# FFN activation path: rounding and residual of the intermediate tiles move to new engines under a separate `round_inter` stage, with the FFN schedule rewritten around it

A Trainium2 kernel in raw Bass, reviewed for correctness before it was run.

## The reference

~~~python
import numpy as np
import jax
import jax.numpy as jnp
def _softmax(x, axis=-1):
    return jax.nn.softmax(x, axis=axis)
def _gelu(x):
    return jax.nn.gelu(x, approximate=True)
def _silu(x):
    return jax.nn.silu(x)
def _sigmoid(x):
    return jax.nn.sigmoid(x)
def _layernorm(x, axis=-1, eps=1e-05):
    m = jnp.mean(x, axis=axis, keepdims=True)
    v = jnp.var(x, axis=axis, keepdims=True)
    return (x - m) / jnp.sqrt(v + eps)
def _scatter_add(tgt, idx, src, axis=0):
    return tgt.at[idx].add(src)
def _segment_sum(src, seg, n):
    return jax.ops.segment_sum(src, seg, n)
kernel_name = 'mk_xattn_ffn_d1_seqx_r4_129f37'
def setup_inputs(seed: int=0):
    np.random.seed(seed)
    _w = jnp.asarray
    def _rec_inputs():
        import jax
        import jax.numpy as jnp
        _rk = jax.random.key(seed)
        x = 7.22e-05 + 1 * jax.random.normal(jax.random.fold_in(_rk, 1), (4, 512, 512), jnp.float32)
        _lenS = 512 - jax.random.randint(jax.random.fold_in(_rk, 7), (4,), 0, max(1, 512 // 4) + 1, jnp.int32)
        _lenS2 = 512 - jax.random.randint(jax.random.fold_in(_rk, 8), (4,), 0, max(1, 512 // 4) + 1, jnp.int32)
        _ctx_1024P = jax.random.normal(jax.random.fold_in(_rk, 11), (4, 16, 256), jnp.float32)
        _ctx_1024c = jax.random.dirichlet(jax.random.fold_in(_rk, 511), 0.3 * jnp.ones((16,), jnp.float32), (4, 512))
        _ctx_1024t = jnp.einsum('bsk,bkd->bsd', _ctx_1024c, _ctx_1024P)
        _ctx_1024t = _ctx_1024t * jax.lax.rsqrt(jnp.mean(jnp.square(_ctx_1024t)) + 1e-12) * 0.953939
        ctx_1024 = 2.81802e-05 + 1.00001 * (_ctx_1024t + 0.3 * jax.random.normal(jax.random.fold_in(_rk, 611), (4, 512, 256), jnp.float32))
        return (x, ctx_1024)
    x, ctx_1024 = _rec_inputs()
    def _L0_xattn_setup():
        import jax, jax.numpy as jnp
        import numpy as np
        key = jax.random.key(seed)
        ks = jax.random.split(key, 6)
        B, L, N, C, D = (8, 128, 512, 256, 128)
        return {'teacher_logits': jax.random.normal(ks[0], (B, L, N), dtype=jnp.float32), 'teacher_features': jax.random.normal(ks[1], (B, N, C), dtype=jnp.float32), 'Wq': jax.random.normal(ks[2], (D, C), dtype=jnp.float32) * (1.0 / np.sqrt(C)), 'bq': jnp.zeros((D,), dtype=jnp.float32), 'Wk': jax.random.normal(ks[3], (D, C), dtype=jnp.float32) * (1.0 / np.sqrt(C)), 'bk': jnp.zeros((D,), dtype=jnp.float32)}
    _L0_xattn_all = _L0_xattn_setup()
    _L0_xattn_in = {k: v for k, v in _L0_xattn_all.items() if k in ('Wq', 'bq', 'Wk', 'bk')}
    del _L0_xattn_all
    def _L0_ffn_setup():
        import jax, jax.numpy as jnp
        import numpy as np
        HIDDEN = 512
        INTER = 2048
        COMPRESSION = 128.9
        def _n_ctrl(out_size, in_size):
            return max(16, int(out_size * in_size / COMPRESSION))
        def _catmull_rom_grid(n_ctrl, n_samples):
            t = np.linspace(0.0, n_ctrl - 1.0, n_samples, dtype=np.float64)
            i = np.clip(np.floor(t).astype(np.int64), 0, n_ctrl - 2)
            f = (t - i).astype(np.float32)
            idx = np.stack([np.clip(i + k, 0, n_ctrl - 1) for k in (-1, 0, 1, 2)], axis=0)
            return (jnp.asarray(idx.astype(np.int32)), jnp.asarray(f))
        def spline_reconstruct(control_points, out_size, in_size):
            n = out_size * in_size
            idx, f = _catmull_rom_grid(control_points.shape[0], n)
            p0, p1, p2, p3 = (control_points[idx[0]], control_points[idx[1]], control_points[idx[2]], control_points[idx[3]])
            f2 = f * f
            f3 = f2 * f
            w = 0.5 * (2.0 * p1 + (p2 - p0) * f + (2.0 * p0 - 5.0 * p1 + 4.0 * p2 - p3) * f2 + (3.0 * p1 - p0 - 3.0 * p2 + p3) * f3)
            return w.reshape(out_size, in_size)
        key = jax.random.key(seed)
        k0, k1, k2, k3 = jax.random.split(key, 4)
        hidden_states = jax.random.normal(k0, (4, 512, HIDDEN), dtype=jnp.float32)
        gate_cp = jax.random.normal(k1, (_n_ctrl(INTER, HIDDEN),), dtype=jnp.float32) * 0.02
        up_cp = jax.random.normal(k2, (_n_ctrl(INTER, HIDDEN),), dtype=jnp.float32) * 0.02
        down_cp = jax.random.normal(k3, (_n_ctrl(HIDDEN, INTER),), dtype=jnp.float32) * 0.02
        return {'hidden_states': hidden_states, 'gate_cp': gate_cp, 'up_cp': up_cp, 'down_cp': down_cp}
    _L0_ffn_all = _L0_ffn_setup()
    _L0_ffn_in = {k: v for k, v in _L0_ffn_all.items() if k in ('gate_cp', 'up_cp', 'down_cp')}
    del _L0_ffn_all
    return {'x': x, 'ctx_1024': ctx_1024, 'L0_xattn_Wq': _L0_xattn_in['Wq'], 'L0_xattn_bq': _L0_xattn_in['bq'], 'L0_xattn_Wk': _L0_xattn_in['Wk'], 'L0_xattn_bk': _L0_xattn_in['bk'], 'L0_ffn_gate_cp': _L0_ffn_in['gate_cp'], 'L0_ffn_up_cp': _L0_ffn_in['up_cp'], 'L0_ffn_down_cp': _L0_ffn_in['down_cp']}
def reference(x, ctx_1024, L0_xattn_Wq, L0_xattn_bq, L0_xattn_Wk, L0_xattn_bk, L0_ffn_gate_cp, L0_ffn_up_cp, L0_ffn_down_cp):
    import jax
    import jax.numpy as jnp
    def _L0_xattn_ref(teacher_logits, teacher_features, Wq, bq, Wk, bk):
        import jax, jax.numpy as jnp
        import numpy as np
        query = jnp.einsum('bnc,dc->bnd', teacher_features, Wq) + bq
        key = jnp.einsum('bnc,dc->bnd', teacher_features, Wk) + bk
        energy = jnp.einsum('bnd,bmd->bnm', query, key)
        attention = jax.nn.softmax(energy, axis=-1)
        x_m = jnp.einsum('bln,bmn->blm', teacher_logits, attention)
        return x_m
    def _L0_ffn_ref(hidden_states, gate_cp, up_cp, down_cp):
        import jax, jax.numpy as jnp
        import numpy as np
        HIDDEN = 512
        INTER = 2048
        COMPRESSION = 128.9
        def _n_ctrl(out_size, in_size):
            return max(16, int(out_size * in_size / COMPRESSION))
        def _catmull_rom_grid(n_ctrl, n_samples):
            t = np.linspace(0.0, n_ctrl - 1.0, n_samples, dtype=np.float64)
            i = np.clip(np.floor(t).astype(np.int64), 0, n_ctrl - 2)
            f = (t - i).astype(np.float32)
            idx = np.stack([np.clip(i + k, 0, n_ctrl - 1) for k in (-1, 0, 1, 2)], axis=0)
            return (jnp.asarray(idx.astype(np.int32)), jnp.asarray(f))
        def spline_reconstruct(control_points, out_size, in_size):
            n = out_size * in_size
            idx, f = _catmull_rom_grid(control_points.shape[0], n)
            p0, p1, p2, p3 = (control_points[idx[0]], control_points[idx[1]], control_points[idx[2]], control_points[idx[3]])
            f2 = f * f
            f3 = f2 * f
            w = 0.5 * (2.0 * p1 + (p2 - p0) * f + (2.0 * p0 - 5.0 * p1 + 4.0 * p2 - p3) * f2 + (3.0 * p1 - p0 - 3.0 * p2 + p3) * f3)
            return w.reshape(out_size, in_size)
        gate_w = spline_reconstruct(gate_cp, INTER, HIDDEN)
        up_w = spline_reconstruct(up_cp, INTER, HIDDEN)
        down_w = spline_reconstruct(down_cp, HIDDEN, INTER)
        gate = jnp.einsum('bsh,ih->bsi', hidden_states, gate_w)
        up = jnp.einsum('bsh,ih->bsi', hidden_states, up_w)
        inter = jax.nn.silu(gate) * up
        return jnp.einsum('bsi,hi->bsh', inter, down_w)
    x = x + _L0_xattn_ref(_layernorm(x, axis=-1), ctx_1024, L0_xattn_Wq, L0_xattn_bq, L0_xattn_Wk, L0_xattn_bk)
    x = x + _L0_ffn_ref(_layernorm(x, axis=-1), L0_ffn_gate_cp, L0_ffn_up_cp, L0_ffn_down_cp)
    return x
_drawn_inputs = setup_inputs
def setup_inputs(seed=0):
    import zlib
    import numpy as np
    out = dict(_drawn_inputs(seed))
    spreads = {'L0_xattn_bq': (0.0, 0.1), 'L0_xattn_bk': (0.0, 0.1)}
    factors = {}
    for name, (base, spread) in spreads.items():
        noise = np.random.default_rng([zlib.crc32(name.encode()), seed]).standard_normal(out[name].shape)
        drawn = base * np.exp(spread * noise) if base else spread * noise
        out[name] = jnp.asarray(drawn.astype(out[name].dtype))
    for name, factor in factors.items():
        out[name] = (out[name] * factor).astype(out[name].dtype)
    return out
~~~

## The kernel before

This version passed the check below.

Parts that the change does not touch are left out, as marked.

~~~python
import numpy as np
import concourse.bass as bass
from concourse import mybir
from contextlib import ExitStack
BF16 = mybir.dt.np(mybir.dt.bfloat16)
B, TOK, HID, CTX, DK, INTER = 4, 512, 512, 256, 128, 2048
NCTRL = int(INTER * HID / 128.9)
STEP = (NCTRL - 1) / (INTER * HID - 1)
PERIOD = 1 / STEP
P = 128
NT = HID // P
CLS = 4
MT = INTER // P
G_NODES = 4 * CLS + 1
G_FN = 2 * G_NODES
G_K = 3 * G_FN
WIN = 4
D_NODES = 16
D_FN = 2 * D_NODES
D_CELLS = WIN * (D_NODES - 1)
LAG = 3
CHUNKS = 3 * 4
HALF = 64
WIDTH = PERIOD / 4
S2, S3 = 256.0, 2048.0
EPS = 1e-5
# ... lines 27 to 70 left out
def constants():
# ... lines 72 to 78 left out
    c["g_basis"] = np.tile(u.transpose(1, 0, 2)[:, :, None], (1, 1, 3, 1)).reshape(P, CLS * G_K).astype(np.float32)
# ... lines 80 to 97 left out
    c["g_pick"] = np.tile(pick.reshape(32, CLS * 2 * P), (4, 1)).astype(BF16)
# ... lines 99 to 120 left out
    c["d_spread"] = np.tile(spread.reshape(HALF, INTER), (2, 1)).astype(BF16)
# ... lines 122 to 125 left out
def xattn_spline_ffn_kernel(nc: bass.Bass, d, out: bass.AP):
    f32, f32r, bf16, fp16 = mybir.dt.float32, mybir.dt.float32r, mybir.dt.bfloat16, mybir.dt.float16
    ALU, ACT, AX = mybir.AluOpType, mybir.ActivationFunctionType, mybir.AxisListType
    ctx = ExitStack()
    with ctx:
        def sb(name, shape, dt, stack=ctx):
            return stack.enter_context(nc.sbuf_tensor(name, shape, dt))
        def sem(name):
            return ctx.enter_context(nc.semaphore(name))
# ... lines 135 to 182 left out
        d_r = sb("d_r", [P, MT, HID], f32r)
        ih = sb("ih", [P, MT, TOK], f32r)
        xres = sb("xres", [P, NT, HID], f32)
        inter = sb("inter", [P, 3, TOK], f32)
        il = sb("il", [P, 2, TOK], f32r)
        zd = sb("zd", [P, WIN, TOK], f32r)
        zg = zd[0:G_K, WIN - 1, :]
# ... lines 190 to 212 left out
        bank = [ctx.enter_context(nc.psum_tensor(f"bank{n}", [P, 512], f32)) for n in range(8)]
# ... lines 214 to 216 left out
        names = """wqk_in bqk_in ident_in basis_in ctx_in x_in xt_in win_in r_in node_in upnode_in dnode_in dbasis_in knot_in
# ... lines 218 to 222 left out
            stats2 mv2_done ve2_done rstd2_done xn2_done xn2T_mm xn2t_copied xn2r_done
            x1_kept zg_mm zg_hi zg_done g_mm u_mm silu_done mult_done ih_done il_done zd_mm zd_hi zd_done
            out_mm out_added"""
        s = {n: sem(n) for n in names.split()}
# ... lines 227 to 307 left out
            st.xm(0, 3)
            st.residual(10)
            for t in range(2, 4):
                st.add_xm(0, t)
            st.spread(12)
            st.stack_parts(7)
            st.spread(13)
            for r in range(11, 13):
                st.residual(r)
            st.tap_products(11)
            st.tap_sums(9)
            st.stack_parts(8)
            st.spread(14)
            st.tap_sums(10)
            st.stack_parts(9)
            for r in range(13, 15):
                st.residual(r)
            st.tap_sums(11)
            st.residual(15)
            st.spread(15)
            st.residual(16)
            st.spread(16)
            st.cast_t(0, 0)
            st.norm_t(0, 0)
            st.spread(17)
            for k in range(10, 12):
                st.stack_parts(k)
            for r in range(17, 20):
                st.residual(r)
            for r in range(18, 21):
                st.spread(r)
            for r in range(20, 22):
                st.residual(r)
            st.cast_t(0, 1)
            st.down_factors()
            st.norm_t(0, 1)
            st.cast_t(0, 2)
            st.spread(21)
            for t in range(2, 4):
                st.norm_t(0, t)
            st.cast_t(0, 3)
            st.spread(22)
            st.residual(22)
            st.spread(23)
            st.residual(23)
        def ffn(st, b, a=None):
            st.project(b)
            for m in range(2):
                st.activate(b, m)
            if a is not None:
                st.qk(a)
            st.gate_up(b, 0)
            st.activate(b, 2)
            for m in range(1, 3):
                st.gate_up(b, m)
            st.activate(b, 3)
            st.gate_up(b, 3)
            st.activate(b, 4)
            st.down_basis(b, 0)
            st.gate_up(b, 4)
            st.down_basis(b, 1)
            st.activate(b, 5)
            st.gate_up(b, 5)
            st.activate(b, 6)
            st.down_basis(b, 2)
            st.down_split(b, 0)
            st.activate(b, 7)
            st.gate_up(b, 6)
            st.down_basis(b, 3)
            st.gate_up(b, 7)
            st.down_basis(b, 4)
            st.gate_up(b, 8)
            st.down_basis(b, 5)
            for m in range(8, 10):
                st.activate(b, m)
            st.gate_up(b, 9)
            st.activate(b, 10)
            st.down_basis(b, 6)
            st.gate_up(b, 10)
            st.down_basis(b, 7)
            st.gate_up(b, 11)
            st.down_basis(b, 8)
            st.down_split(b, 1)
            for m in range(11, 13):
                st.activate(b, m)
            st.gate_up(b, 12)
            for m in range(13, 15):
                st.activate(b, m)
            st.down_basis(b, 9)
            st.gate_up(b, 13)
            st.down_split(b, 2)
            st.down_basis(b, 10)
            st.gate_up(b, 14)
            st.down_basis(b, 11)
            st.gate_up(b, 15)
            st.activate(b, 15)
            st.down_basis(b, 12)
            if a is not None:
                st.split_x(a)
                st.softmax(a, 0)
                st.energy(a, 0)
            st.down_basis(b, 13)
            if a is not None:
                st.softmax(a, 1)
                st.energy(a, 1)
            st.down(b, 0, range(MT - LAG))
            for m in range(14, 16):
                st.down_basis(b, m)
            if a is not None:
                st.energy(a, 2)
            st.down_split(b, 3)
            if a is not None:
                st.energy(a, 3)
                st.softmax(a, 2)
            st.down(b, 0, range(MT - LAG, MT))
            if a is not None:
                st.softmax(a, 3)
            st.down(b, 1, range(MT))
            if a is not None:
                st.scale(a)
                st.split_prob(a, 0)
                for t in range(2):
                    st.prob_t(a, t)
                st.split_prob(a, 1)
            for t in range(2):
                st.down_tail(b, t)
            if a is not None:
                st.prob_t(a, 2)
                st.split_prob(a, 2)
                st.prob_t(a, 3)
                st.split_prob(a, 3)
                for t in range(3):
                    st.xm(a, t)
                st.stats(a)
                st.mean_shift(a)
                for t in range(2):
                    st.add_xm(a, t)
                st.xm(a, 3)
                for t in range(2, 4):
                    st.add_xm(a, t)
                st.cast_t(a, 0)
            st.down(b, 2, range(MT))
            st.down_tail(b, 2)
            if a is not None:
# ... lines 452 to 531 left out
        def _(act):
            class Stages:
                def constants():
                    pass
                def split_windows(a):
                    c = slice(a * HID, (a + 1) * HID)
                    act.wait_ge(s["win_in"], 6 * 16)
                    nc.scalar.activation(win_h[:, c], win[:, c], ACT.Copy).then_inc(s["win_hi"], 1)
                def qk(b):
                    for n in range(2):
                        act.wait_ge(s["qk_mm"], 2 * b + n + 1)
                        if n == 0:
                            act.wait_ge(s["bqk_in"], 2 * 16)
                            if not (isinstance(b, int) and b == 0):
                                act.wait_ge(s["x1_added"], NT * b)
                        nc.scalar.activation(qk_[:, n], abank[n][:], ACT.Identity, bias=bqk[:, n:n + 1]).then_inc(s["qk_done"], 1)
                def stats(b):
# ... lines 549 to 551 left out
                def softmax(b, t):
                    act.wait_ge(s["max_done"], NT * b + t + 1)
                    if t == 0 and not (isinstance(b, int) and b == 0):
                        act.wait_ge(s["zg_mm"], b)
                    nc.scalar.activation(prob[:, t], abank[t % 2][:], ACT.Exp, bias=nmax[:, t:t + 1],
                                         accum_out=rsum[:, t:t + 1]).then_inc(s["exp_done"], 1)
# ... lines 558 to 567 left out
                def split_prob(b, t):
                    act.wait_ge(s["pT_mm"], NT * b + t + 1)
                    nc.scalar.activation(ph[:, t], abank[t % 2][:], ACT.Copy).then_inc(s["ph_done"], 1)
                def split_x(b):
                    act.wait_ge(s["xt_in"], 16 * (b + 1))
                    if not (isinstance(b, int) and b == 0):
                        act.wait_ge(s["u_mm"], MT * b)
                    nc.scalar.activation(xh[:], xT[:], ACT.Copy).then_inc(s["xh_done"], 1)
                def tap_products(k):
                    pass
                def tap_sums(k):
                    c = chunk(k)
                    act.wait_ge(s["tap_sum"], k + 1)
                    if k >= 2:
                        act.wait_ge(s["stack_mm"], k - 1)
                    for n in range(c["low"]):
                        last = nc.scalar.activation(c["parts"][:, :, n].bitcast(f32r), c["val"], ACT.Copy)
                    last.then_inc(s["stack_hi"], 1)
                def stack_parts(k):
                    dst = chunk(k)["dst"]
                    act.wait_ge(s["stack_mm"], k + 1)
                    nc.scalar.activation(dst, bank[4 + k % 2][0:dst.shape[0], :], ACT.Copy).then_inc(s["stack_out"], 1)
                def jump_inputs():
                    act.wait_ge(s["knot_in"], 32)
                    nc.scalar.activation(knots[:, 2], knots[:, 2], ACT.Copy, scale=0.75).then_inc(s["jump_k2"], 1)
                def jumps():
                    for k in range(2):
                        act.wait_ge(s["jump_d"], k + 1)
                        nc.scalar.activation(jump[k], (ja, jb)[k], ACT.Copy).then_inc(s["jump_hi"], 1)
                def down_factors():
                    act.wait_ge(s["dbasis_in"], 16)
                    for k in (0, 1, 3):
                        last = nc.scalar.activation(d_u[:, :, k], basis_f[:], ACT.Copy)
                    last.then_inc(s["du_hi"], 1)
                def xm(b, t):
                    pass
                def add_xm(b, t):
                    act.wait_ge(s["xm_mm"], NT * b + t + 1)
                    if t == 0:
                        act.wait_ge(s["nmr_done"], b + 1)
                    if t >= 2:
                        act.wait_ge(s["x1_added"], NT * b + t - 1)
                    nc.scalar.activation(xm_[:, t % 2], abank[t % 2][:], ACT.Identity, bias=nmr1[:, t:t + 1],
                                         scale=rstd1[:, t:t + 1]).then_inc(s["xm_scaled"], 1)
                def cast_t(b, t):
                    act.wait_ge(s["xn2T_mm"], NT * b + t + 1)
                    nc.scalar.activation(xn2T[:, t], abank[t % 2][:], ACT.Copy).then_inc(s["xn2t_copied"], 1)
                def norm_t(b, t):
                    pass
                def project(b):
                    act.wait_ge(s["zg_mm"], b + 1)
                    if isinstance(b, int) and b == 0 or not isinstance(b, int):
                        act.wait_ge(s["res_done"], 2 * CLS + MT)
                    nc.scalar.activation(zg, zgbank[0:G_K, :], ACT.Copy).then_inc(s["zg_hi"], 1)
                def gate_up(b, m):
                    pass
                def activate(b, m):
                    act.wait_ge(s["g_mm"], MT * b + m + 1)
                    if m >= 3:
                        act.wait_ge(s["il_done"], MT * b + m - 2)
                    nc.scalar.activation(inter[:, m % 3], gbank[m % 2][:], ACT.Silu).then_inc(s["silu_done"], 1)
                def down_basis(b, m):
                    pass
                def down_split(b, w):
                    act.wait_ge(s["zd_mm"], MT * b + CLS * (w + 1))
                    nc.scalar.activation(zd[:, w], zdbank[w][:], ACT.Copy).then_inc(s["zd_hi"], 1)
                def down(b, t, tiles):
                    pass
                def down_tail(b, t):
                    pass
            qk_, xm_ = qk, xm
            program(act, Stages)
        @block.vector
        def _(dve):
            V = nc.vector
            class Stages:
                def constants():
                    V.memset(eps[:], EPS)
                    V.memset(ones[:], 1.0).then_inc(s["out_stored"], 1)
                    V.memset(neghalf[:], -0.5).then_inc(s["consts_set"], 1)
                def split_windows(a):
                    c = slice(a * HID, (a + 1) * HID)
                    dve.wait_ge(s["win_hi"], a + 1)
                    V.scalar_tensor_tensor(win_hl[:, c], win_h[:, c], g_winlow[:], win[:, c], ALU.mult, ALU.add).then_inc(s["win_split"], 1)
                def qk(b):
                    pass
                def stats(b):
                    dve.wait_ge(s["x_in"], 16 * (b + 1))
                    for t in range(NT):
                        last = V.bn_stats(bst1[:, t], x[:, t])
                    last.then_inc(s["stats1"], 1)
                    dve.wait_ge(s["consts_set"], 1)
                    dve.wait_ge(s["stats1"], b + 1)
                    for t in range(NT):
                        last = V.bn_aggr(mv1[:, t], bst1[:, t])
                    last.then_inc(s["mv1_done"], 1)
                def mean_shift(b):
                    dve.wait_ge(s["rstd1_done"], b + 1)
                    V.scalar_tensor_tensor(nmr1[:], mv1[:, :, 0], -1.0, rstd1[:], ALU.mult, ALU.mult).then_inc(s["nmr_done"], 1)
                def energy(b, t):
                    pass
                def softmax(b, t):
                    dve.wait_ge(s["energy_mm"], NT * b + t + 1)
                    V.tensor_reduce(nmax[:, t:t + 1], abank[t % 2][:], AX.X, ALU.max, negate=True).then_inc(s["max_done"], 1)
                def scale(b):
                    dve.wait_ge(s["exp_done"], NT * (b + 1))
                    V.reciprocal(rinv[:], rsum[:]).then_inc(s["rinv_done"], 1)
                    dve.wait_ge(s["rinv_done"], b + 1)
                    for t in range(NT):
# ... lines 677 to 697 left out
                def split_prob(b, t):
                    dve.wait_ge(s["ph_done"], NT * b + t + 1)
                    V.tensor_tensor(pl[:, t], abank[t % 2][:], ph[:, t].bitcast(f32), ALU.subtract).then_inc(s["pl_done"], 1)
                def split_x(b):
                    dve.wait_ge(s["xh_done"], b + 1)
                    V.tensor_tensor(xl[:], xT[:], xh[:].bitcast(f32), ALU.subtract).then_inc(s["xsplit_done"], 1)
                def tap_products(k):
                    pass
# ... lines 706 to 711 left out
                def stack_parts(k):
                    c = chunk(k)
                    dve.wait_ge(s["stack_hi"], k + 1)
                    V.tensor_tensor(c["parts"][:, :, c["low"]].bitcast(f32r), c["val"], c["parts"][:, :, 0], ALU.subtract).then_inc(s["stack_done"], 1)
                def jump_inputs():
                    pass
                def jumps():
                    dve.wait_ge(s["jump_sums"], 4)
                    V.scalar_tensor_tensor(ja, jb, 2.0, ja, ALU.mult, ALU.add).then_inc(s["jump_d"], 1)
                    V.scalar_tensor_tensor(knots[:, 0], knots[:, 1], -4.0, knots[:, 0], ALU.mult, ALU.add).then_inc(s["jump_c"], 1)
                    dve.wait_ge(s["jump_k2"], 1)
                    dve.wait_ge(s["jump_c"], 1)
                    dve.wait_ge(s["jump_d"], 1)
                    V.scalar_tensor_tensor(jb, knots[:, 0], S2 / S3, knots[:, 2], ALU.mult, ALU.add).then_inc(s["jump_d"], 1)
                    for k in range(2):
                        dve.wait_ge(s["jump_hi"], k + 1)
                        V.tensor_tensor(jump[k][HALF:P], (ja, jb)[k][HALF:P], jump[k][HALF:P], ALU.subtract).then_inc(s["jump_split"], 1)
                def down_factors():
                    dve.wait_ge(s["du_hi"], 1)
                    V.tensor_tensor(d_u[:, :, 2], basis_f[:], d_u[:, :, 0].bitcast(f32), ALU.subtract).then_inc(s["du_done"], 1)
                def xm(b, t):
                    pass
                def add_xm(b, t):
                    dve.wait_ge(s["xm_scaled"], NT * b + t + 1)
                    V.tensor_tensor(x[:, t], x[:, t], xm_[:, t % 2], ALU.add).then_inc(s["x1_added"], 1)
                    dve.wait_ge(s["x1_added"], NT * b + t + 1)
                    V.bn_stats(bst2[:, t], x[:, t]).then_inc(s["stats2"], 1)
                    dve.wait_ge(s["consts_set"], 1)
                    dve.wait_ge(s["stats2"], NT * b + t + 1)
                    V.bn_aggr(mv2[:, t], bst2[:, t]).then_inc(s["mv2_done"], 1)
                    if t:
                        normalise(b, t - 1)
                    if t == NT - 1:
                        normalise(b, t)
                def cast_t(b, t):
                    dve.wait_ge(s["xn2t_copied"], NT * b + t + 1)
                    V.tensor_copy(xn2r[:, t], xn2T[:, t]).then_inc(s["xn2r_done"], 1)
                def norm_t(b, t):
                    pass
                def project(b):
                    dve.wait_ge(s["zg_hi"], b + 1)
                    dve.wait_ge(s["basis_in"], 3 * 16)
                    V.scalar_tensor_tensor(zg, zg.bitcast(f32), g_low[:], zgbank[0:G_K, :], ALU.mult, ALU.add).then_inc(s["zg_done"], 1)
                def gate_up(b, m):
                    pass
                def activate(b, m):
                    dve.wait_ge(s["silu_done"], MT * b + m + 1)
                    dve.wait_ge(s["u_mm"], MT * b + m + 1)
                    V.tensor_tensor(inter[:, m % 3], inter[:, m % 3], ubank[m % 2][:], ALU.mult).then_inc(s["mult_done"], 1)
                    dve.wait_ge(s["mult_done"], MT * b + m + 1)
                    V.tensor_copy(ih[:, m], inter[:, m % 3]).then_inc(s["ih_done"], 1)
                def down_basis(b, m):
                    pass
                def down_split(b, w):
                    dve.wait_ge(s["zd_hi"], WIN * b + w + 1)
                    V.scalar_tensor_tensor(zd[:, w], zd[:, w].bitcast(f32), d_low[:], zdbank[w][:], ALU.mult, ALU.add).then_inc(s["zd_done"], 1)
                def down(b, t, tiles):
                    pass
                def down_tail(b, t):
                    dve.wait_ge(s["out_mm"], NT * b + t + 1)
                    dve.wait_ge(s["x1_kept"], b + 1)
                    V.tensor_tensor(xres[:, t], xres[:, t], obank[t][:], ALU.add).then_inc(s["out_added"], 1)
            def normalise(b, t):
                dve.wait_ge(s["rstd2_done"], NT * b + t + 1)
                V.tensor_scalar(xn2[:, t], x[:, t], mv2[:, t, 0:1], rstd2[:, t:t + 1], ALU.subtract, ALU.mult).then_inc(s["xn2_done"], 1)
            xm_ = xm
            program(dve, Stages)
        @block.gpsimd
        def _(pool):
            G = nc.gpsimd
            class Stages:
                def constants():
                    pass
                def split_windows(a):
                    pass
                def qk(b):
                    pass
                def stats(b):
                    pool.wait_ge(s["consts_set"], 1)
                    pool.wait_ge(s["mv1_done"], b + 1)
                    G.tensor_tensor(ve1[:], mv1[:, :, 1], eps[:], ALU.add).then_inc(s["ve1_done"], 1)
                    pool.wait_ge(s["ve1_done"], b + 1)
                    G.tensor_tensor(rstd1[:], ve1[:], neghalf[:], ALU.pow).then_inc(s["rstd1_done"], 1)
                def energy(b, t):
                    pass
                def softmax(b, t):
                    pass
                def mean_shift(b):
                    pass
                def scale(b):
                    pass
                def spread(r):
                    pass
                def residual(r):
                    pool.wait_ge(s["res_mul"], 2 * r + 2)
                    if r < 2 * CLS:
                        dst = gu_r[r // CLS][:, r % CLS]
                    else:
                        if r == 2 * CLS:
                            pool.wait_ge(s["tap_mul"], 8)
                        if r == 2 * CLS + 8:
                            pool.wait_ge(s["tap_mul"], CHUNKS)
                        if r == 2 * CLS + MT - 2:
                            pool.wait_ge(s["du_done"], 1)
                        dst = d_r[:, r - 2 * CLS]
                    G.tensor_tensor(dst, prod2[:, r % 2, 0], prod2[:, r % 2, 1], ALU.add).then_inc(s["res_done"], 1)
                def prob_t(b, t):
                    pass
                def split_prob(b, t):
                    pass
                def split_x(b):
                    pass
                def tap_products(k):
                    c = chunk(k)
                    if k in (0, 4, 8):
                        need, count = {0: ("node_in", 32), 4: ("upnode_in", 16), 8: ("dnode_in", 32)}[k]
                        pool.wait_ge(s[need], count)
                    if k >= 2:
                        pool.wait_ge(s["tap_sum"], k - 1)
                    G.tensor_tensor(c["prod"].rearrange("p (n v t) -> p n v t", v=2, t=4), c["coef"], c["points"], ALU.mult).then_inc(s["tap_mul"], 1)
                def tap_sums(k):
                    pass
                def stack_parts(k):
                    pass
                def jump_inputs():
                    pool.wait_ge(s["knot_in"], 32)
                    pool.wait_ge(s["win_split"], CLS)
                    G.tensor_tensor(ja, knots[:, 0], knots[:, 4], ALU.subtract).then_inc(s["jump_sums"], 1)
                    G.tensor_tensor(jb, knots[:, 3], knots[:, 1], ALU.subtract).then_inc(s["jump_sums"], 1)
                    pool.wait_ge(s["jump_sums"], 2)
                    G.tensor_tensor(knots[:, 0], knots[:, 0], knots[:, 4], ALU.add).then_inc(s["jump_sums"], 1)
                    G.tensor_tensor(knots[:, 1], knots[:, 1], knots[:, 3], ALU.add).then_inc(s["jump_sums"], 1)
                def jumps():
                    pass
                def down_factors():
                    pass
                def xm(b, t):
                    pass
                def add_xm(b, t):
                    pool.wait_ge(s["mv2_done"], NT * b + t + 1)
                    G.tensor_tensor(ve2[:, t:t + 1], mv2[:, t, 1:2], eps[:, t:t + 1], ALU.add).then_inc(s["ve2_done"], 1)
                    pool.wait_ge(s["ve2_done"], NT * b + t + 1)
                    G.tensor_tensor(rstd2[:, t:t + 1], ve2[:, t:t + 1], neghalf[:, t:t + 1], ALU.pow).then_inc(s["rstd2_done"], 1)
                def cast_t(b, t):
                    pass
                def norm_t(b, t):
                    pass
                def project(b):
                    pool.wait_ge(s["res_done"], 2 * CLS + MT)
                    pool.wait_ge(s["x1_added"], NT * (b + 1))
                    pool.wait_ge(s["out_stored"], 16 * NT * b + 1)
                    G.tensor_tensor(xres[:], x[:], ones[:].broadcast_to([P, NT, HID]), ALU.mult).then_inc(s["x1_kept"], 1)
                def gate_up(b, m):
                    pass
                def activate(b, m):
                    pool.wait_ge(s["ih_done"], MT * b + m + 1)
                    if m >= 2:
                        pool.wait_ge(s["zd_mm"], MT * b + m - 1)
                    G.tensor_tensor(il[:, m % 2], inter[:, m % 3], ih[:, m].bitcast(f32), ALU.subtract).then_inc(s["il_done"], 1)
                def down_basis(b, m):
                    pass
                def down_split(b, w):
                    pass
                def down(b, t, tiles):
                    pass
                def down_tail(b, t):
                    pass
            program(pool, Stages)
        @block.tensor
        def _(pe):
            mm = nc.tensor.matmul
            class Stages:
                def constants():
                    pe.wait_ge(s["wqk_in"], 2 * 16)
                def split_windows(a):
                    pass
                def qk(b):
                    pe.wait_ge(s["ctx_in"], 16 * (b + 1))
                    pe.wait_ge(s["xn2t_copied"], NT * b)
                    for n in range(2):
                        for c in range(CTX // P):
                            last = mm(abank[n][:], wqk[:, n, c], ctxT[:, c], start=c == 0, stop=c == CTX // P - 1)
                        last.then_inc(s["qk_mm"], 1)
                def stats(b):
                    pass
                def energy(b, t):
                    if t == 0:
                        pe.wait_ge(s["qk_done"], 2 * b + 2)
                    if t >= 2:
                        pe.wait_ge(s["exp_done"], NT * b + t - 1)
                    mm(abank[t % 2][:], qk_[:, 0, t * P:(t + 1) * P], qk_[:, 1], start=True, stop=True).then_inc(s["energy_mm"], 1)
                def softmax(b, t):
                    pass
                def mean_shift(b):
                    pass
                def scale(b):
                    pass
                def residual(r):
                    pass
                def spread(r):
                    if r >= 2:
                        pe.wait_ge(s["res_mul"], 2 * (r - 1))
                    if r < CLS:
                        pe.wait_ge(s["win_split"], r + 1)
                    if r == 2 * CLS:
                        pe.wait_ge(s["jump_split"], 2)
# ... lines 918 to 958 left out
                    pass
                def xm(b, t):
                    if t == 0:
                        pe.wait_ge(s["xsplit_done"], b + 1)
                        pe.wait_ge(s["pl_done"], NT * (b + 1))
                    if t >= 2:
                        pe.wait_ge(s["xm_scaled"], NT * b + t - 1)
                    c = slice(t * P, (t + 1) * P)
                    for n in range(NT):
                        mm(abank[t % 2][:], xh[:, n, c], ph[:, n], start=n == 0, stop=False)
                        mm(abank[t % 2][:], xh[:, n, c], pl[:, n], start=False, stop=False)
                        last = mm(abank[t % 2][:], xl[:, n, c], ph[:, n], start=False, stop=n == NT - 1)
                    last.then_inc(s["xm_mm"], 1)
                def add_xm(b, t):
                    pass
                def norm_t(b, t):
                    if t == 0:
                        pe.wait_ge(s["xn2_done"], NT * (b + 1))
                        pe.wait_ge(s["xm_scaled"], NT * (b + 1))
                    if t >= 2:
                        pe.wait_ge(s["xn2t_copied"], NT * b + t - 1)
                    for l in range(NT):
                        last = nc.tensor.transpose(abank[t % 2][:, l * P:(l + 1) * P], xn2[:, l, t * P:(t + 1) * P], ident[:])
                    last.then_inc(s["xn2T_mm"], 1)
                def cast_t(b, t):
                    pass
                def project(b):
                    pe.wait_ge(s["xn2t_copied"], NT * (b + 1))
                    pe.wait_ge(s["stack_out"], CHUNKS)
                    pe.wait_ge(s["basis_in"], 3 * 16)
                    for a in range(CLS):
                        last = mm(zgbank[0:G_K, :], g_basis[:, a], xn2T[:, a], start=a == 0, stop=a == CLS - 1)
                    last.then_inc(s["zg_mm"], 1)
                def gate_up(b, m):
                    w, a = m // CLS, m % CLS
                    if m == 0:
                        pe.wait_ge(s["zg_done"], b + 1)
                        pe.wait_ge(s["xn2r_done"], NT * (b + 1))
                        pe.wait_ge(s["res_done"], 2 * CLS + MT)
                    for n, (dst, read) in enumerate(((gbank, "silu_done"), (ubank, "mult_done"))):
                        if m >= 2:
                            pe.wait_ge(s[read], MT * b + m - 1)
                        mm(dst[m % 2][:], gu_r[n][:, a, w * P:(w + 1) * P], xn2r[:, a], start=True, stop=False)
                    for n, (dst, done) in enumerate(((gbank, "g_mm"), (ubank, "u_mm"))):
                        mm(dst[m % 2][:], gu_v[n][:, m], zg, start=False, stop=True).then_inc(s[done], 1)
                def activate(b, m):
                    pass
                def down_basis(b, m):
                    w, a = m // CLS, m % CLS
                    if a == 0 and w >= 2:
                        pe.wait_ge(s["zd_done"], WIN * b + w - 1)
                    if m == 0:
                        pe.wait_ge(s["du_done"], 1)
                    pe.wait_ge(s["il_done"], MT * b + m + 1)
                    u = d_u[:, m].rearrange("p k f -> p (k f)")
                    mm(zdbank[w][:], u, ih[:, m], start=a == 0, stop=False)
                    mm(zdbank[w][:], u, il[:, m % 2], start=False, stop=a == CLS - 1).then_inc(s["zd_mm"], 1)
                def down_split(b, w):
                    pass
                def down(b, t, tiles):
                    if t == 0:
                        if tiles[0] == 0:
                            pe.wait_ge(s["silu_done"], MT * b + MT - 1)
                        pe.wait_ge(s["ih_done"], MT * b + tiles[-1] + 1)
                    if t == 1:
                        pe.wait_ge(s["mult_done"], MT * (b + 1))
                    for m in tiles:
                        mm(obank[t][:], ih[:, m, t * P:(t + 1) * P], d_r[:, m], start=m == 0, stop=False)
                def down_tail(b, t):
                    if t == 0:
                        pe.wait_ge(s["zd_done"], WIN * (b + 1))
                    for w in range(WIN):
                        last = mm(obank[t][:], zd[:, w, t * P:(t + 1) * P], d_v[:, w], start=False, stop=w == WIN - 1)
                    last.then_inc(s["out_mm"], 1)
            qk_, spread_ = qk, spread
            program(pe, Stages)
def kernel(x, ctx_1024, L0_xattn_Wq, L0_xattn_bq, L0_xattn_Wk, L0_xattn_bk, L0_ffn_gate_cp, L0_ffn_up_cp, L0_ffn_down_cp):
    import concourse.bacc as bacc
    from concourse.bass_utils import run_bass_kernel_spmd
    c, at, hidden, _ = constants()
    x, ctx_1024, wq, bq, wk, bk, gate, up, down = (np.asarray(a) for a in (
        x, ctx_1024, L0_xattn_Wq, L0_xattn_bq, L0_xattn_Wk, L0_xattn_bk, L0_ffn_gate_cp, L0_ffn_up_cp, L0_ffn_down_cp))
    x, context = x[:, :, hidden], ctx_1024[:, hidden]
    def tiled(a):
        return a.reshape(*a.shape[:-2], -1, P, a.shape[-1]).swapaxes(-3, -2)
    arrays = dict(
        c, x=tiled(x), xT=tiled(x.swapaxes(1, 2)), ctxT=tiled(context.swapaxes(1, 2)),
        wqT=tiled(wq.T), wkT=tiled(wk.T), bq=bq.reshape(DK, 1), bk=bk.reshape(DK, 1),
        g_node=gate[at["g_node"]].reshape(P, -1), u_node=up[at["g_node"]].reshape(P, -1),
        g_win=gate[at["g_win"]], u_win=up[at["g_win"]],
        d_node=down[at["d_node"]].reshape(P, -1), d_knot=down[at["d_knot"]].reshape(P, -1))
    arrays = {f"in_{k}": np.ascontiguousarray(v) for k, v in arrays.items()}
    nc = bacc.Bacc("TRN2", target_bir_lowering=False, num_devices=1)
    d = {k[3:]: nc.dram_tensor(k, v.shape, mybir.dt.from_np(v.dtype), kind="ExternalInput").ap() for k, v in arrays.items()}
    out = nc.dram_tensor("out", (B, NT, P, HID), mybir.dt.float32, kind="ExternalOutput").ap()
# ... lines 1054 to 1058 left out
~~~

## The change

The change takes GpSimd out of the per-tile FFN chain. After the Vector engine forms silu(gate)·up in `inter`, the Scalar engine now rounds it into `ih` and the Vector engine subtracts to get the low part `il`. Both steps live in a new stage, `round_inter(b, m)`, placed about one tile behind `activate`, so that neither engine has to sit on the round trip of the tile it has just produced. Semaphore names, counts, buffers and arithmetic are meant to stay as they were.

~~~diff
--- before.py
+++ after.py
@@ -351,57 +351,73 @@
             st.spread(23)
             st.residual(23)
         def ffn(st, b, a=None):
             st.project(b)
-            for m in range(2):
-                st.activate(b, m)
+            st.activate(b, 0)
+            st.activate(b, 1)
+            st.round_inter(b, 0)
             if a is not None:
                 st.qk(a)
             st.gate_up(b, 0)
             st.activate(b, 2)
+            st.round_inter(b, 1)
             for m in range(1, 3):
                 st.gate_up(b, m)
             st.activate(b, 3)
+            st.round_inter(b, 2)
             st.gate_up(b, 3)
             st.activate(b, 4)
+            st.round_inter(b, 3)
             st.down_basis(b, 0)
             st.gate_up(b, 4)
             st.down_basis(b, 1)
             st.activate(b, 5)
+            st.round_inter(b, 4)
             st.gate_up(b, 5)
             st.activate(b, 6)
+            st.round_inter(b, 5)
             st.down_basis(b, 2)
             st.down_split(b, 0)
             st.activate(b, 7)
+            st.round_inter(b, 6)
             st.gate_up(b, 6)
             st.down_basis(b, 3)
             st.gate_up(b, 7)
             st.down_basis(b, 4)
             st.gate_up(b, 8)
             st.down_basis(b, 5)
-            for m in range(8, 10):
-                st.activate(b, m)
+            st.activate(b, 8)
+            st.round_inter(b, 7)
+            st.activate(b, 9)
+            st.round_inter(b, 8)
             st.gate_up(b, 9)
             st.activate(b, 10)
+            st.round_inter(b, 9)
             st.down_basis(b, 6)
             st.gate_up(b, 10)
             st.down_basis(b, 7)
             st.gate_up(b, 11)
             st.down_basis(b, 8)
             st.down_split(b, 1)
-            for m in range(11, 13):
-                st.activate(b, m)
+            st.activate(b, 11)
+            st.round_inter(b, 10)
+            st.activate(b, 12)
+            st.round_inter(b, 11)
             st.gate_up(b, 12)
-            for m in range(13, 15):
-                st.activate(b, m)
+            st.activate(b, 13)
+            st.round_inter(b, 12)
+            st.activate(b, 14)
+            st.round_inter(b, 13)
             st.down_basis(b, 9)
             st.gate_up(b, 13)
             st.down_split(b, 2)
             st.down_basis(b, 10)
             st.gate_up(b, 14)
             st.down_basis(b, 11)
             st.gate_up(b, 15)
             st.activate(b, 15)
+            st.round_inter(b, 14)
+            st.round_inter(b, 15)
             st.down_basis(b, 12)
             if a is not None:
                 st.split_x(a)
                 st.softmax(a, 0)
@@ -625,8 +641,11 @@
                     act.wait_ge(s["g_mm"], MT * b + m + 1)
                     if m >= 3:
                         act.wait_ge(s["il_done"], MT * b + m - 2)
                     nc.scalar.activation(inter[:, m % 3], gbank[m % 2][:], ACT.Silu).then_inc(s["silu_done"], 1)
+                def round_inter(b, m):
+                    act.wait_ge(s["mult_done"], MT * b + m + 1)
+                    nc.scalar.activation(ih[:, m], inter[:, m % 3], ACT.Copy).then_inc(s["ih_done"], 1)
                 def down_basis(b, m):
                     pass
                 def down_split(b, w):
                     act.wait_ge(s["zd_mm"], MT * b + CLS * (w + 1))
@@ -757,10 +776,13 @@
                 def activate(b, m):
                     dve.wait_ge(s["silu_done"], MT * b + m + 1)
                     dve.wait_ge(s["u_mm"], MT * b + m + 1)
                     V.tensor_tensor(inter[:, m % 3], inter[:, m % 3], ubank[m % 2][:], ALU.mult).then_inc(s["mult_done"], 1)
-                    dve.wait_ge(s["mult_done"], MT * b + m + 1)
-                    V.tensor_copy(ih[:, m], inter[:, m % 3]).then_inc(s["ih_done"], 1)
+                def round_inter(b, m):
+                    dve.wait_ge(s["ih_done"], MT * b + m + 1)
+                    if m >= 2:
+                        dve.wait_ge(s["zd_mm"], MT * b + m - 1)
+                    V.tensor_tensor(il[:, m % 2], inter[:, m % 3], ih[:, m].bitcast(f32), ALU.subtract).then_inc(s["il_done"], 1)
                 def down_basis(b, m):
                     pass
                 def down_split(b, w):
                     dve.wait_ge(s["zd_hi"], WIN * b + w + 1)
@@ -863,12 +885,11 @@
                     G.tensor_tensor(xres[:], x[:], ones[:].broadcast_to([P, NT, HID]), ALU.mult).then_inc(s["x1_kept"], 1)
                 def gate_up(b, m):
                     pass
                 def activate(b, m):
-                    pool.wait_ge(s["ih_done"], MT * b + m + 1)
-                    if m >= 2:
-                        pool.wait_ge(s["zd_mm"], MT * b + m - 1)
-                    G.tensor_tensor(il[:, m % 2], inter[:, m % 3], ih[:, m].bitcast(f32), ALU.subtract).then_inc(s["il_done"], 1)
+                    pass
+                def round_inter(b, m):
+                    pass
                 def down_basis(b, m):
                     pass
                 def down_split(b, w):
                     pass
@@ -1001,8 +1022,10 @@
                         mm(dst[m % 2][:], gu_r[n][:, a, w * P:(w + 1) * P], xn2r[:, a], start=True, stop=False)
                     for n, (dst, done) in enumerate(((gbank, "g_mm"), (ubank, "u_mm"))):
                         mm(dst[m % 2][:], gu_v[n][:, m], zg, start=False, stop=True).then_inc(s[done], 1)
                 def activate(b, m):
+                    pass
+                def round_inter(b, m):
                     pass
                 def down_basis(b, m):
                     w, a = m // CLS, m % CLS
                     if a == 0 and w >= 2:
~~~

## The check

The check is the build for the chip, then a run in the instruction-level simulator with its race detector on. The run must end, and the outputs must be finite and agree with the reference within bounds. The ways it can end:

A. it passes
B. a data race: two accesses to the same memory (SBUF, PSUM or DRAM) that nothing orders, a PSUM bank conflict among them
C. a semaphore race: a wait that different increments can meet, or an increment or clear that is not ordered with a wait and can change what the wait sees
D. deadlock or hang: instructions wait on each other for ever, whether the build finds the cycle, the simulator stops, or the run times out
E. NaN or inf turns up in an output or on the way
F. wrong values: finite, but they differ from the reference by more than the check allows
G. a read of memory that was never written or still holds another tile's data, or an access out of bounds
H. the build refuses the kernel: no space, an operand or instruction that the hardware rules do not allow, or a check of the builder such as low-precision accumulation
I. the chip stops the program with an error

## The review, before the run

The riskiest point is a cyclic wait, since ACT and DVE now each wait on the other inside one tile. After that come buffer reuse and any ordering that used to come from Pool.

**Program orders in the FFN**
- PE is unchanged: gu0–gu3, db0, gu4, db1, gu5, db2 and so on to gu15, db12, energy(a,0), db13.
- ACT: act0, act1, round0, [qk], act2, round1, act3, round2, … act15, round14, round15. The first three down_splits fall after round5, round9 and round13.
- DVE: mult0, mult1, il0, mult2, il1, … mult15, il14, il15, with its down_splits in the same places.

**Deadlock**
- `activate(m)` on ACT waits for il(m-3). On DVE that precedes mult(m-1), and it needs only round(m-3), which is earlier on ACT, and db(m-5).
- round(m) needs mult(m), whose silu is earlier on ACT. DVE reaches mult(m) after il(m-2), which needs round(m-2) and db(m-4).
- il(m) waits `zd_mm` ≥ m-1, so db(m-2). db(m-2) sits behind gu(m+1) on PE, which needs only mult(m-1), and it needs il(m-2).
- Example: il2 needs db0, behind gu3. gu3 needs `mult_done` ≥ 2 and db0 needs `il_done` ≥ 1, both earlier on DVE.
- Window edges: db8 waits `zd_done` ≥ 1, met by down_split 0 after il5. db12 waits ≥ 2, met by down_split 1 after il9. ACT's down_split 0 needs db3, which needs il3.
- Tail: il15 needs `zd_mm` ≥ 14, so db13, behind `energy(a, 0)` on PE. That waits only on `qk_done`, incremented by ACT right after round0. db13 needs il13. DVE therefore reaches `split_x` and `softmax`.
- ACT's `qk(a)` now sits behind round0. PE issues qk's matmuls before gu0, and nothing up to gu3 needs `qk_done`.

**Counts**
- `ih_done` gets 16 increments per batch, all from ACT. `il_done` gets 16, all from DVE. `mult_done` keeps 16. Every wait has the form `MT * b + …` against one in-order producer, so no semaphore race appears.

**Buffers**
- `inter[:, m % 3]`: written by silu, updated by mult, read by round (`mult_done`) and by il (`ih_done`, which also orders it after mult). Rewritten by act(m+3) after `il_done` ≥ m+1. For m < 3 of the next batch, `g_mm` follows db15, which waited for il15.
- `ih[:, m]`: PE reads it in down_basis (`il_done`, transitively `ih_done`) and in down (`ih_done`). The next batch's rewrite waits `mult_done`, which followed `u_mm` of matmuls issued after all the previous downs.
- `il[:, m % 2]`: rewritten only after `zd_mm` ≥ m-1. The first two tiles of a batch are covered through `u_mm`.
- If prologue scratch shares space with these buffers, their first writes still follow `g_mm` (`inter`) or `u_mm` (`ih`, `il`). PE has by then waited `res_done` 24 and `stack_out` 12.
- No PSUM access changes engine. `mult` still reads `ubank` under `u_mm`, and gate_up still waits `silu_done` and `mult_done`.

**Ordering lost from Pool**
- `rstd1` is rewritten after `mv1_done`, which on DVE follows every `xm_scaled` wait of the previous batch.
- `rstd2` is rewritten after `mv2_done`, behind the earlier `normalise`.
- `xres` is guarded by `x1_kept` and `out_stored`.
- The x reload sits in omitted code. It would need `x1_kept` itself, because it can run ahead of most il tiles.

**Dtypes and numerics**
- ACT `Copy` into f32r followed by a DVE subtract against `.bitcast(f32)` is already the `xh`/`xl` pattern. Any rounding difference in `ih` lands in `il`. Both DVE inputs start at partition 0.

**Stage classes**
- ACT, DVE, Pool and PE all define `round_inter`. The sync block is omitted. The whole omitted span is about 80 lines, too short for the rest of `ffn`, `program` and a full 30-method stage class, so sync most likely does not run `ffn`.

Least trust goes to the tail, where il14 and il15 now hold DVE until db12 and db13. It closes as shown.

Chances: A 0.89, B 0.04, C 0.01, D 0.03, E 0.005, F 0.01, G 0.005, H 0.01, I 0.00.

Forecast: A.

## The result

The version passed the check. It also gave the right result on a Trainium2 chip.

## Which parts matter

Each of these was run through the same check:

- the change without its part at lines 355 to 361 (from `for m in range(2):`) of the kernel before: deadlocked ("DeadlockException: Deadlock detected! / simulate(): machine quiescent with 13 timeline(s) still parked — deadlock: /   core 0 I-1362: parked on SemWait { wait: SyncWait { sync_type: semaphore, id: 149, ant_name: Some("mv1_done"), wait_mode: sem_ge_reg, wait_value: None, wait_reg: Some("Pool_tmp_1359") }, receive_overhead_ns: 35 }")

## Why

**The rounding chain inside one tile.** `inter[:, m % 3]` now passes from ACT to DVE, back to ACT and back to DVE.
- `round_inter` on ACT opens with `act.wait_ge(s["mult_done"], MT * b + m + 1)`, so the copy into `ih` follows the product.
- DVE then opens with `dve.wait_ge(s["ih_done"], MT * b + m + 1)` before the subtract.
- The old wait of DVE on its own `mult_done` is gone, but the `ih_done` wait contains it, because ACT waited for `mult_done` before it raised `ih_done`. Without the `ih_done` wait the subtract could read `ih` before ACT wrote it (not run).

**The lag between `activate` and `round_inter`.** On ACT, `activate(b, m)` for m ≥ 3 waits `il_done` ≥ `MT * b + m - 2`, which means `il(m-3)`. Both engines issue `round_inter(m-3)` before `activate(m)`, so the wait always looks backwards. A lag of three tiles would put `activate(3)` ahead of `round_inter(0)` and close a cycle (by count, not run).

**What the run with a part left out shows.** The part of the change at lines 355 to 361 adds the calls `round_inter(b, 0)` and `round_inter(b, 1)`; without that part the first rounding call is `round_inter(b, 2)`. In the first batch:
- On ACT the order is `activate(3)`, then `round_inter(2)`. `activate(3)` waits `il_done` ≥ 1.
- On DVE the order is also `activate(3)`, then `round_inter(2)`. Only the latter can make the first `il_done` increment, and in front of it `activate(3)` waits `silu_done` ≥ 4, which is ACT's `activate(3)`.
- So ACT waits for DVE and DVE waits for ACT. PE's `down_basis(b, 0)` waits for the same `il_done`.

Even with the order repaired, DVE's `round_inter(2)` waits `ih_done` ≥ 3 while ACT would have made one increment. The simulator reported a deadlock. The one parked wait it prints, Pool on `mv1_done`, fits: Pool's `activate` and `round_inter` are empty, so it runs ahead to a later `stats` whose DVE half is never reached. The other twelve parked timelines are not printed, so the ACT–DVE cycle rests on the count.

**Reuse of `il`.** It has two slots. For m ≥ 2, `il(m)` waits `zd_mm` ≥ `MT * b + m - 1`, so `down_basis(m-2)` has read the slot. These waits now hold DVE instead of Pool.

**The tail.** DVE's `il(15)` waits for `down_basis(13)`. On PE that comes after `energy(a, 0)`, which needs only `qk_done`, and before `energy(a, 2)`, which waits `exp_done`. That chain goes back through `max_done` to DVE's `softmax(a, 0)`, which is issued after `il(15)`. Had `energy(a, 2)` come before `down_basis(13)`, PE and DVE would wait on each other (not run).

**Numerics.** The split is unchanged: `il` is `inter` minus whatever landed in `ih`. The existing `xh`/`xl` pair already uses an ACT `Copy` followed by a DVE subtract.

**Not settled.** No run removes a single wait, so the need for each is argued from the code. The x reload, the rest of `ffn` and `program` lie in omitted lines. No timing is shown, so a gain in speed is unproved.

## On a chip

The result states that this version was also right on a Trainium2 chip, so little is left open for these inputs. The Trainium skill's VectorE page says a Vector instruction's drain does not make a same-engine read after write safe. Here DVE's second read of `inter` goes through the `mult_done` and `ih_done` semaphores (the code), so it does not rely on the drain; speed on the chip is not shown.

## The review in hindsight

The forecast was right. The step that decided it was tracing both engines' orders against "`activate(m)` on ACT waits for il(m-3)", together with the count of 16 increments per batch for `ih_done` and `il_done`. The run with a part left out breaks exactly those two points: it removes two of the sixteen calls, and ACT's `activate(3)` then has no earlier `il` to wait for.

The review named the tail as the place of least trust and closed it correctly through `energy(a, 0)` and `qk_done`. It did not name the nearest dangerous neighbour: `energy(a, 2)` depends on a DVE `softmax` issued after il15, and is harmless only because PE issues it after `down_basis(b, 13)`.

That the sync block does not run `ffn` was inferred from the length of the omitted lines and marked as likely only. The pass is consistent with it.

## What to carry to other kernels

When a step moves onto an in-order engine that already waits on its partner, write the orders of both engines, and of any third engine they wait on, side by side and check that no chain of waits leads back to the instruction it started from. Check the first trips separately, where guards such as `if m >= 3` switch on. A staged call that is skipped removes its semaphore increments as well as its work: here, dropping the part that held the first two calls stopped the whole kernel. Before a same-engine wait is removed, check that a wait that remains already contains it, as here `ih_done` contains `mult_done`.
